# Reordering the Vector and Tensor engine steps of the per-edge MLP pipeline: count reciprocal, scan release and next-group transposes

A Trainium2 kernel in raw Bass, reviewed for correctness before it was run.

## The reference

~~~python
import numpy as np
import jax
import jax.numpy as jnp
def _softmax(x, axis=-1):
    return jax.nn.softmax(x, axis=axis)
def _gelu(x):
    return jax.nn.gelu(x, approximate=True)
def _silu(x):
    return jax.nn.silu(x)
def _sigmoid(x):
    return jax.nn.sigmoid(x)
def _layernorm(x, axis=-1, eps=1e-05):
    m = jnp.mean(x, axis=axis, keepdims=True)
    v = jnp.var(x, axis=axis, keepdims=True)
    return (x - m) / jnp.sqrt(v + eps)
def _scatter_add(tgt, idx, src, axis=0):
    return tgt.at[idx].add(src)
def _segment_sum(src, seg, n):
    return jax.ops.segment_sum(src, seg, n)
kernel_name = 'mk_gnn_preln_d2_gnn_r64_64d637'
def setup_inputs(seed: int=0):
    np.random.seed(seed)
    _w = jnp.asarray
    def _rec_inputs():
        import jax
        import jax.numpy as jnp
        _gk = jax.random.key(seed)
        x = -0.0005121 + 1.001 * jax.random.normal(jax.random.fold_in(_gk, 1), (100000, 64), jnp.float32)
        src = jax.random.randint(jax.random.fold_in(_gk, 2), (50000,), 0, 100000, jnp.int32)
        dst = jax.random.randint(jax.random.fold_in(_gk, 3), (50000,), 0, 100000, jnp.int32)
        _o = jnp.argsort(dst, stable=True)
        src = src[_o]
        dst = dst[_o]
        edge_attr_32 = -5.16925e-05 + 1.00005 * jax.random.normal(jax.random.fold_in(_gk, 13), (50000, 32), jnp.float32)
        edge_weight = jax.random.uniform(jax.random.fold_in(_gk, 15), (50000,), jnp.float32, 0.0, 0.999999)
        return (x, src, dst, edge_attr_32, edge_weight)
    x, src, dst, edge_attr_32, edge_weight = _rec_inputs()
    def _L0_gnn_setup():
        import jax, jax.numpy as jnp
        import numpy as np
        N_NODES = 50000
        N_EDGES = 12500
        D_IN = 64
        D_OUT = 64
        key = jax.random.key(seed)
        k_feat, k_src, k_dst, k_ew, k_wn, k_bn, k_ws = jax.random.split(key, 7)
        feat = jax.random.normal(k_feat, (N_NODES, D_IN), dtype=jnp.float32)
        src = jax.random.randint(k_src, (N_EDGES,), 0, N_NODES, dtype=jnp.int64)
        dst = jax.random.randint(k_dst, (N_EDGES,), 0, N_NODES, dtype=jnp.int64)
        edge_weight = jax.random.uniform(k_ew, (N_EDGES,), dtype=jnp.float32)
        W_neigh = jax.random.normal(k_wn, (D_IN, D_OUT), dtype=jnp.float32) / np.sqrt(D_IN)
        b_neigh = jax.random.normal(k_bn, (D_OUT,), dtype=jnp.float32) * 0.01
        W_self = jax.random.normal(k_ws, (D_OUT, D_IN), dtype=jnp.float32) / np.sqrt(D_IN)
        return {'feat': feat, 'src': src, 'dst': dst, 'edge_weight': edge_weight, 'W_neigh': W_neigh, 'b_neigh': b_neigh, 'W_self': W_self}
    _L0_gnn_all = _L0_gnn_setup()
    _L0_gnn_in = {k: v for k, v in _L0_gnn_all.items() if k in ('W_neigh', 'b_neigh', 'W_self')}
    del _L0_gnn_all
    def _L1_gnn_setup():
        import jax, jax.numpy as jnp
        import numpy as np
        N_NODES = 100000
        N_EDGES = 50000
        EDGE_OUT = 32
        HID = 128
        NODE_OUT = 64
        N_GRAPHS = 16
        key = jax.random.key(seed)
        ks = jax.random.split(key, 9)
        x = jax.random.normal(ks[0], (N_NODES, 64), dtype=jnp.float32)
        edge_index = jax.random.randint(ks[1], (2, N_EDGES), 0, N_NODES, dtype=jnp.int64)
        edge_attr = jax.random.normal(ks[2], (N_EDGES, EDGE_OUT), dtype=jnp.float32)
        u = jax.random.normal(ks[3], (N_GRAPHS, 1), dtype=jnp.float32)
        batch = jnp.sort(jax.random.randint(ks[4], (N_NODES,), 0, N_GRAPHS, dtype=jnp.int64))
        d_in = 3 * EDGE_OUT + 1
        W1 = jax.random.normal(ks[5], (d_in, HID), dtype=jnp.float32) / np.sqrt(d_in)
        b1 = jnp.zeros((HID,), dtype=jnp.float32)
        W2 = jax.random.normal(ks[6], (HID, NODE_OUT), dtype=jnp.float32) / np.sqrt(HID)
        b2 = jnp.zeros((NODE_OUT,), dtype=jnp.float32)
        return {'x': x, 'edge_index': edge_index, 'edge_attr': edge_attr, 'u': u, 'batch': batch, 'W1': W1, 'b1': b1, 'W2': W2, 'b2': b2}
    _L1_gnn_all = _L1_gnn_setup()
    _L1_gnn_in = {k: v for k, v in _L1_gnn_all.items() if k in ('u', 'W1', 'b1', 'W2', 'b2')}
    del _L1_gnn_all
    return {'x': x, 'src': src, 'dst': dst, 'edge_attr_32': edge_attr_32, 'edge_weight': edge_weight, 'L0_gnn_W_neigh': _L0_gnn_in['W_neigh'], 'L0_gnn_b_neigh': _L0_gnn_in['b_neigh'], 'L0_gnn_W_self': _L0_gnn_in['W_self'], 'L1_gnn_u': _L1_gnn_in['u'], 'L1_gnn_W1': _L1_gnn_in['W1'], 'L1_gnn_b1': _L1_gnn_in['b1'], 'L1_gnn_W2': _L1_gnn_in['W2'], 'L1_gnn_b2': _L1_gnn_in['b2']}
def reference(x, src, dst, edge_attr_32, edge_weight, L0_gnn_W_neigh, L0_gnn_b_neigh, L0_gnn_W_self, L1_gnn_u, L1_gnn_W1, L1_gnn_b1, L1_gnn_W2, L1_gnn_b2):
    import jax
    import jax.numpy as jnp
    def _L0_gnn_ref(feat, src, dst, edge_weight, W_neigh, b_neigh, W_self):
        import jax, jax.numpy as jnp
        import numpy as np
        N_NODES = 50000
        N_EDGES = 12500
        D_IN = 64
        D_OUT = 64
        msg = feat[src] * edge_weight[:, None]
        agg = jax.ops.segment_sum(msg, dst, num_segments=feat.shape[0])
        neigh_feat = agg @ W_neigh + b_neigh
        self_feat = feat @ W_self.T
        return neigh_feat + self_feat
    def _L1_gnn_ref(x, edge_index, edge_attr, u, batch, W1, b1, W2, b2):
        import jax, jax.numpy as jnp
        import numpy as np
        N_NODES = 100000
        N_EDGES = 50000
        EDGE_OUT = 32
        HID = 128
        NODE_OUT = 64
        N_GRAPHS = 16
        N = x.shape[0]
        row = edge_index[0]
        seg_sum = jax.ops.segment_sum(edge_attr, row, num_segments=N)
        seg_max = jax.ops.segment_max(edge_attr, row, num_segments=N)
        cnt = jax.ops.segment_sum(jnp.ones((edge_attr.shape[0], 1), edge_attr.dtype), row, num_segments=N)
        seg_mean = seg_sum / jnp.maximum(cnt, 1.0)
        seg_max = jnp.where(cnt > 0, seg_max, 0.0)
        h = jnp.concatenate([seg_sum, seg_max, seg_mean, u[batch]], axis=1)
        h = jax.nn.relu(h @ W1 + b1)
        return h @ W2 + b2
    edge_index = jnp.stack([src, dst])
    batch0 = jnp.zeros((100000,), jnp.int32)
    h = jnp.maximum(_layernorm(x, axis=-1), 0.0)
    x = x + _L0_gnn_ref(h, src, dst, edge_weight, L0_gnn_W_neigh, L0_gnn_b_neigh, L0_gnn_W_self)
    h = jnp.maximum(_layernorm(x, axis=-1), 0.0)
    x = x + _L1_gnn_ref(h, edge_index, edge_attr_32, L1_gnn_u, batch0, L1_gnn_W1, L1_gnn_b1, L1_gnn_W2, L1_gnn_b2)
    return x
_drawn_inputs = setup_inputs
def setup_inputs(seed=0):
    import zlib
    import numpy as np
    out = dict(_drawn_inputs(seed))
    spreads = {'L1_gnn_b1': (0.0, 0.1), 'L1_gnn_b2': (0.0, 0.1)}
    factors = {'L0_gnn_b_neigh': 6.786}
    for name, (base, spread) in spreads.items():
        noise = np.random.default_rng([zlib.crc32(name.encode()), seed]).standard_normal(out[name].shape)
        drawn = base * np.exp(spread * noise) if base else spread * noise
        out[name] = jnp.asarray(drawn.astype(out[name].dtype))
    for name, factor in factors.items():
        out[name] = (out[name] * factor).astype(out[name].dtype)
    return out
~~~

## The kernel before

This version passed the check below.

Parts that the change does not touch are left out, as marked.

~~~python
import math
from contextlib import ExitStack
import concourse.bass as bass
from concourse import mybir
F32 = mybir.dt.float32
BF16 = mybir.dt.bfloat16
F16 = mybir.dt.float16
I32 = mybir.dt.int32
U32 = mybir.dt.uint32
ALU = mybir.AluOpType
ACT = mybir.ActivationFunctionType
AX = mybir.AxisListType.X
P = 128
GT = 8
DIGIT = 32
FLT_MAX = 3.4028234663852886e38
EPS = 1e-5
class Own:
    def __init__(self, sem, paced):
        self.sem, self.paced, self.done, self.n, self.at, self.per = sem, paced, 0, 0, None, 0
    def fold(self):
        self.done += self.n
# ... lines 23 to 34 left out
    def skip(self):
        self.n += 1
        self.eng.sem_inc(self.sem, 1)
    def note(self, ins):
        self.n += 1
        ins.then_inc(self.sem, 1)
        value = self.done + self.n
        return value if self.at is None else self.at * self.per + value
    def __call__(self, ins):
        value = self.note(ins)
        self.eng.wait_ge(self.sem, value)
        if self.paced is not None and not isinstance(value, int):
            self.eng.sem_inc(self.paced, 1)
def graph_layers(nc, x, src, dst, attr, weight, w_neigh, b_neigh, w_self, u, w1, b1, w2, b2, out):
    N, D = x.shape
    E, DE = attr.shape
    HID = w1.shape[1]
    KU = 3 * DE
    FT = E // P
    TAIL = E - FT * P
    NW = -(-N // P)
    LASTN = N - (NW - 1) * P
    NG = 2 * (-(-(FT + 1) // (2 * GT)))
    NT = NG * GT
    FG = FT // GT
    RT = FT - FG * GT
    RE = DE + 1
    PARTS = 3
    KEY = PARTS * D // 2
    RM = KEY + 1
    LANES = DIGIT * DIGIT
    assert D == 64 and DE == 32 and HID == P and 0 < TAIL < P and NW <= LANES and FG % 2 == 0
    ctx = ExitStack()
    with ctx:
        def sb(name, shape, dt=F32):
            return ctx.enter_context(nc.sbuf_tensor(name, shape, dt))
        def sem(name):
            return ctx.enter_context(nc.semaphore(name))
        def dram(name, shape, dt=F32):
            return nc.dram_tensor(name, shape, dt, kind="Internal").ap()
        ROWS = E + P + 48
# ... lines 76 to 121 left out
        CODES = ("lane", "dst", "node")
# ... lines 123 to 175 left out
        aT = [sb(f"aT{b}", [KU, 512]) for b in range(2)]
        inv = [sb(f"inv{b}", [P, 4]) for b in range(2)]
        uT = [sb(f"uT{b}", [KU, 512]) for b in range(2)]
        part = lambda b, n, k: work[b][:, n, k:k + 4, :].rearrange("p k c -> p (k c)")
# ... lines 180 to 184 left out
        ps = [ctx.enter_context(nc.psum_tensor(f"ps{n}", [P, 512], F32)) for n in range(8)]
# ... lines 186 to 196 left out
        TRIPS = NG // 2
# ... lines 198 to 218 left out
        def rank_dve(dve, own, r, name, index):
# ... lines 220 to 222 left out
            with dve.Fori(0, TRIPS) as i:
                own.loop(i, 16)
                for b in range(2):
# ... lines 226 to 233 left out
                    own(nc.vector.tensor_copy(hist[b][:, :, 0], begin[1 - b][:, :, GT]))
                    scanned = own.note(nc.vector.tensor_tensor_scan(
                        begin[b][:, :, :].rearrange("p l k -> p (l k)"), chain_mask[:, :, :].rearrange("p l k -> p (l k)"),
                        hist[b][:, :, :].rearrange("p l k -> p (l k)"), 0.0, ALU.mult, ALU.add))
                    ranked_tiles(g + 1, 1 - b, name).then_inc(r["oh"], 1)
                    dve.wait_ge(own.sem, scanned)
                    own(nc.vector.tensor_copy(begin_p[b][:, 0, :, :], begin[b][:, :, :]))
                    nc.vector.tensor_tensor(begin_p[b][:, 1, :, :], begin[b][:, :, :], begin_p[b][:, 0, :, :],
# ... lines 242 to 295 left out
        def rank_act(act, own, r, stage=None):
# ... lines 297 to 300 left out
            def step(g, b, count):
                own.step(g, 2 + (stage is not None))
                act.wait_ge(r["h"], g + 1)
                act.sem_inc(paced["act"], 1)
# ... lines 305 to 314 left out
                act.sem_inc(r["t_used"], 1)
                if stage is not None:
                    if isinstance(g, int) and g == 0:
                        own.skip()
                    else:
# ... lines 320 to 363 left out
        def norm_scale(dve, own, b, count, scale):
            dve.wait_ge(ln["root"], count)
            own(nc.vector.reciprocal(stat[b][:, 2, :], stat[b][:, 3, :]))
            if scale is not None:
                own(nc.vector.tensor_tensor(stat[b][:, 2, :], stat[b][:, 2, :], scale, ALU.mult))
            return nc.vector.scalar_tensor_tensor(h[b][:, :, :], xc[b][:, :, :], 0.0, wide(stat[b][:, 2, :]),
# ... lines 370 to 399 left out
        ATTR_LOADS = FG // 2 + 2
        MG = FG + 1
# ... lines 402 to 407 left out
        with nc.Block() as block:
# ... lines 409 to 564 left out
            def _(pe):
                def tally(g, b, first=False, final=False):
                    pe.wait_ge(hg["oh"], g + 1)
                    for c in range(3):
                        for k in range(GT):
                            last = nc.tensor.matmul(ps[c][0:DIGIT, 0:DIGIT], oh_hi[b][:, c, k, :], oh_lo[b][:, c, k, :],
                                                    start=(first and k == 0), stop=(final and k == GT - 1))
                    last.then_inc(hg["used"], 1)
                pe.wait_ge(made["const"], 1)
# ... lines 574 to 599 left out
        with nc.Block() as block:
# ... lines 601 to 661 left out
            def _(dve):
# ... lines 663 to 669 left out
                def step(g, b, count):
# ... lines 671 to 675 left out
                    dve.sem_inc(msg["x_used"], 1)
                    if isinstance(g, int) and g == 0:
                        for _ in range(3):
                            own.skip()
# ... lines 680 to 700 left out
                    pe.wait_ge(msg["hT"], g + 1)
                    for k in range(4):
                        last = nc.tensor.matmul(ps[1 + b][:, P * k:P * k + P], hT[b][:, k, :], wn2[:, :],
                                                start=True, stop=True)
                    last.then_inc(msg["m_ps"], 1)
                with pe.Fori(0, FG // 2) as i:
                    for b in range(2):
                        step(i * 2 + b, b)
                step(FG, 0)
                pe.wait_ge(msg["row"], MG)
                with pe.If(pe.value_load(unsorted_i[0:1, 0:1], min_val=0, max_val=1) > 0):
                    rank_pe(pe, r_dst)
                with pe.Else():
                    pe.sem_inc(paced["pe"], 1)
            @block.scalar
            def _(act):
                own = own_waits(act, "act")
                def step(g, b, count):
                    norm_square(act, b, g + 1)
                    norm_root(act, b, g + 1)
                    act.wait_ge(msg["hT_ps"], g + 1)
                    evacuate_hT(b, msg["hT"])
                nc.scalar.activation(root_eps[:, :], eps_t[:, :], ACT.Sqrt)
                stage_rows(act, own, idx_lane, to_lane, 0, 0, 1)
                with act.Fori(0, FG // 2) as i:
                    own.loop(i, 2)
                    for b in range(2):
                        step(i * 2 + b, b, i + 1)
                        stage_rows(act, own, idx_lane, to_lane, i * 2 + (b + 1), 1 - b, i + (b + 1))
                    own.end(FG // 2)
                step(FG, 0, FG // 2 + 1)
                own.fold()
                done = own.done
                with act.If(act.value_load(unsorted_i[0:1, 0:1], min_val=0, max_val=1) > 0):
                    rank_act(act, own, r_dst)
                    own.fold()
                with act.Else():
                    act.sem_inc(own.sem, own.done - done)
        with nc.Block() as block:
            @block.gpsimd
            def _(pool):
                own = own_waits(pool, "pool")
                scatter_rows(pool, by_node.rearrange("p t c -> (p t) c"), to_node)
            @block.sync
            def _(sp):
                sp.dma_start(rows[:, 0:FT, :], by_lane[:, 0:FT, :]).then_inc(loaded["lane"], 16)
                sp.dma_start(rows[0:TAIL, FT, :], by_lane[0:TAIL, FT, :]).then_inc(loaded["lane"], 16)
                sp.wait_ge(loaded["lane"], 32)
            @block.vector
            def _(dve):
                own = own_waits(dve, "dve")
                dve.wait_ge(loaded["lane"], 32)
                own(nc.vector.tensor_copy(code_i[:, 0:NT], rows[:, :, DE]))
                own(nc.vector.tensor_scalar(code_i[:, :], code_i[:, :], 7, None, ALU.arith_shift_right))
                digits_of(own, "node", code_i)
                rank_dve(dve, own, r_node, "node", idx_node)
            @block.tensor
            def _(pe):
                rank_pe(pe, r_node)
            @block.scalar
            def _(act):
                own = own_waits(act, "act")
                def stage(g, b, count):
                    act.wait_ge(r_node["idx"], g + 1)
                    act.sem_inc(paced["act"], 1)
                    stage_rows(act, own, idx_node, to_node, g, b, count)
                act.wait_ge(loaded["lane"], 32)
                rank_act(act, own, r_node, stage)
        QT = 4
        QG = -(-(FT + 1) // QT)
        QR = FT - (QG - 1) * QT
        q = {n: sem(f"q_{n}") for n in ("staged", "a_ps", "a_used", "s_used", "flags", "scanned", "run", "cnt_ps", "inv",
                                        "inv_ps", "u", "sums", "h_ps", "hid", "v_ps", "row")}
        v_out = [sem(f"v_out{b}") for b in range(2)]
        assert QG % 2 == 0 and QG * QT + QT <= NT
        c_ps = [ps[4][:, QT * b:QT * b + QT] for b in range(2)]
        def over_edges(eng, step):
            step(0, 0, 1)
            step(1, 1, 1)
            with eng.Fori(0, QG // 2 - 2) as i:
                for b in range(2):
                    step(i * 2 + (2 + b), b, i + 2)
            step(QG - 2, 0, QG // 2)
            step(QG - 1, 1, QG // 2)
        with nc.Block() as block:
            @block.sync
            def _(sp):
                sp.dma_start(rows[:, 0:FT, :], by_node[:, 0:FT, :]).then_inc(loaded["node"], 16)
                sp.dma_start(rows[0:TAIL, FT, :], by_node[0:TAIL, FT, :]).then_inc(loaded["node"], 16)
                sp.wait_ge(made["node_copy"], 1)
                sp.dma_start(near_f[1:P, :], node_f[0:P - 1, :]).then_inc(loaded["shift"], 16)
                sp.dma_start(near_f[0:1, 1:NT], node_f[P - 1:P, 0:NT - 1]).then_inc(loaded["shift"], 16)
                sp.wait_ge(made["sign"], 1)
                sp.dma_start(near_f[0:P - 1, :], node_f[1:P, :]).then_inc(loaded["shift"], 16)
                sp.dma_start(near_f[P - 1:P, 0:NT - 1], node_f[0:1, 1:NT]).then_inc(loaded["shift"], 16)
                def store(g, b):
                    sp.wait_ge(q["row"], g + 1)
                    sp.sem_inc(paced["sp"], 1)
                    sp.dma_start(mlp_row[bass.ds(g * (QT * P), QT * P), :].rearrange("(t p) c -> p t c", p=P),
                                 v_row[b][:, :, :]).then_inc(v_out[b], 16)
                prime(sp, v_out)
                with sp.Fori(0, QG // 2 - 1) as i:
                    for b in range(2):
                        store(i * 2 + b, b)
                store(QG - 2, 0)
                sp.wait_ge(q["row"], QG)
                sp.dma_start(mlp_row[(QG - 1) * QT * P:FT * P, :].rearrange("(t p) c -> p t c", p=P),
                             v_row[1][:, 0:QR, :]).then_inc(v_out[1], 16)
                sp.dma_start(mlp_row[FT * P:E, :], v_row[1][0:TAIL, QR, :]).then_inc(v_out[1], 16)
                sp.wait_ge(v_out[0], 16 * (QG // 2 + 1))
                sp.wait_ge(v_out[1], 16 * (QG // 2 + 2))
            @block.gpsimd
            def _(pool):
                own = own_waits(pool, "pool")
                def stage(g, b):
                    pool.wait_ge(q["a_used"], g + 1)
                    pool.sem_inc(paced["pool"], 1)
                    nc.gpsimd.tensor_copy(
                        s_st[b][:, :, :], sign_b[:, bass.ds(g * QT, QT)].unsqueeze(2).to_broadcast([P, QT, KU]))
                    own(nc.gpsimd.tensor_copy(
                        a_st[b][:, :, 0:2 * DE].rearrange("p t (n c) -> p t n c", n=2),
                        rows[:, bass.ds(g * QT, QT), 0:DE].unsqueeze(2).to_broadcast([P, QT, 2, DE])))
                    pool.sem_inc(q["staged"], 1)
                pool.wait_ge(made["keys"], 1)
                stage(0, 0)
                with pool.Fori(0, QG // 2) as i:
                    own.loop(i, 2)
                    for b in range(2):
                        stage(i * 2 + (b + 1), 1 - b)
                    own.end(QG // 2)
            @block.vector
            def _(dve):
                own = own_waits(dve, "dve")
                own(nc.vector.memset(near_f[0:1, 0:1], -3.0))
                dve.wait_ge(loaded["node"], 32)
                own(nc.vector.tensor_copy(node_f[:, :], rows[:, :, DE]))
                dve.sem_inc(made["node_copy"], 1)
                for t in (run[1], uT[1]):
                    own(nc.vector.memset(t[:, :], 0.0))
                dve.wait_ge(loaded["shift"], 32)
                own(nc.vector.tensor_tensor(near_f[:, :], near_f[:, :], node_f[:, :], ALU.is_equal))
                own(nc.vector.tensor_scalar(sign_b[:, :], near_f[:, :], 2.0, -1.0, ALU.mult, ALU.add))
                own(nc.vector.memset(near_f[:, :], -3.0))
                dve.sem_inc(made["sign"], 1)
                dve.wait_ge(loaded["shift"], 64)
                own(nc.vector.tensor_tensor(near_f[:, :], near_f[:, :], node_f[:, :], ALU.is_equal))
                own(nc.vector.tensor_scalar(key_v[:, :], node_f[:, :], 1.0, None, ALU.add))
                own(nc.vector.tensor_tensor(near_f[:, :], near_f[:, :], key_v[:, :], ALU.mult))
                own(nc.vector.tensor_tensor(key_v[:, :], node_f[:, :], near_f[:, :], ALU.subtract))
                dve.sem_inc(made["keys"], 1)
                def mean(g, b, g1):
                    dve.wait_ge(q["inv_ps"], g1)
                    own(nc.vector.tensor_tensor(uT[b][2 * DE:KU, :], run[b][0:DE, :], ps[5][0:DE, :], ALU.mult))
                    dve.sem_inc(q["u"], 1)
                def row_value(g, b, g1, count):
                    dve.wait_ge(q["v_ps"], g1)
                    dve.wait_ge(v_out[b], count * 16)
                    nc.vector.tensor_copy(v_row[b][:, :, KEY], key_v[:, bass.ds(g * QT, QT)])
                    return own.note(nc.vector.tensor_tensor(
                        sq[:, 0:QT, :], ps[6 + b][:, 0:QT * D].rearrange("p (k c) -> p k c", c=D),
                        c0b[:, :].unsqueeze(1).to_broadcast([P, QT, D]), ALU.subtract))
                def row_parts(b, valued):
                    dve.wait_ge(own.sem, valued)
                    split(own, v_row[b][:, :, :], sq[:, 0:QT, :], rest[:, 0:QT, :]).then_inc(q["row"], 1)
                def step(g, b, count):
                    own.step(g, 8)
                    first = isinstance(g, int) and g == 0
                    c = 1 - b
                    dve.wait_ge(q["flags"], g + 1)
                    own(nc.vector.tensor_tensor_scan(run[b][:, :], keep[b][:, :], aT[b][:, :], run[c][:, 511:512],
                                                     ALU.mult, ALU.add))
                    dve.sem_inc(q["run"], 1)
                    if first:
                        own.skip()
                    else:
                        mean(g - 1, c, g)
                    maxed = own.note(nc.vector.tensor_tensor_scan(
                        uT[b][DE:2 * DE, :], cut[b][DE:2 * DE, :], aT[b][DE:2 * DE, :], uT[c][DE:2 * DE, 511:512],
                        ALU.min, ALU.max))
                    early = isinstance(g, int) and g < 2
                    if early:
                        own.skip()
                    else:
                        valued = row_value(g - 2, b, g - 1, count - 1)
                    dve.wait_ge(own.sem, maxed)
                    dve.sem_inc(q["scanned"], 1)
                    dve.wait_ge(q["cnt_ps"], g + 1)
                    own(nc.vector.reciprocal(inv[b][:, :], c_ps[b]))
                    dve.sem_inc(q["inv"], 1)
                    if early:
                        for _ in range(3):
                            own.skip()
                    else:
                        row_parts(b, valued)
                own.fold()
                over_edges(dve, step)
                own.steps_end(QG)
                mean(QG - 1, 1, QG)
                for b in range(2):
                    row_parts(b, row_value(QG - 2 + b, b, QG - 1 + b, QG // 2))
            @block.tensor
            def _(pe):
                def transposes(g, b):
                    pe.wait_ge(q["staged"], g + 1)
                    pe.wait_ge(q["s_used"], g + 1)
                    for k in range(QT):
                        nc.tensor.matmul(ps[0][0:KU, P * k:P * k + P], a_st[b][:, k, :], ident[:, :], start=True, stop=True)
                    for k in range(QT):
                        last = nc.tensor.matmul(ps[1][0:KU, P * k:P * k + P], s_st[b][:, k, :], identb[:, :],
                                                start=True, stop=True)
                    last.then_inc(q["a_ps"], 1)
                def hidden(g, b, g1):
                    pe.wait_ge(q["u"], g1)
                    pe.wait_ge(q["sums"], g1)
                    nc.tensor.matmul(ps[2 + b][:, :], w1_sb[:, :], uT[b][:, :], start=True, stop=True).then_inc(q["h_ps"], 1)
                def outer(g, b, g1):
                    pe.wait_ge(q["hid"], g1)
                    for k in range(QT):
                        last = nc.tensor.matmul(ps[6 + b][:, D * k:D * k + D], hid[b][:, P * k:P * k + P], w2_sb[:, :],
                                                start=True, stop=True)
                    last.then_inc(q["v_ps"], 1)
                def step(g, b, count):
                    pe.wait_ge(q["run"], g + 1)
                    for k in range(QT):
                        last = nc.tensor.matmul(c_ps[b][:, k:k + 1], run[b][2 * DE:2 * DE + 1, P * k:P * k + P],
                                                ones[2 * DE:2 * DE + 1, 0:1], start=True, stop=True)
                    last.then_inc(q["cnt_ps"], 1)
                    if not (isinstance(g, int) and g < 2):
                        outer(g - 2, b, g - 1)
                    if not (isinstance(g, int) and g == 0):
                        hidden(g - 1, 1 - b, g)
                    pe.wait_ge(q["inv"], g + 1)
                    for k in range(QT):
                        last = nc.tensor.matmul(ps[5][0:DE, P * k:P * k + P], inv[b][:, k:k + 1].to_broadcast([P, DE]),
                                                ident[:, :], start=True, stop=True)
                    last.then_inc(q["inv_ps"], 1)
                    if not (isinstance(g, int) and g == QG - 1):
                        transposes(g + 2, b)
                transposes(0, 0)
                transposes(1, 1)
                over_edges(pe, step)
                outer(QG - 2, 0, QG - 1)
                hidden(QG - 1, 1, QG)
                outer(QG - 1, 1, QG)
            @block.scalar
            def _(act):
                own = own_waits(act, "act")
                act.sem_inc(q["a_used"], 2)
                act.sem_inc(q["s_used"], 1)
                act.sem_inc(q["scanned"], 2)
                def evacuate(g, b):
                    act.wait_ge(q["a_ps"], g + 1)
                    act.sem_inc(paced["act"], 1)
                    act.wait_ge(q["scanned"], g + 1)
                    act.sem_inc(paced["act"], 1)
                    nc.scalar.activation(aT[b][:, :], ps[0][0:KU, :], ACT.Copy)
                    nc.scalar.activation(keep[b][:, :], ps[1][0:KU, :], ACT.Relu)
                    own(nc.scalar.activation(cut[b][DE:2 * DE, :], ps[1][DE:2 * DE, :], ACT.Copy, scale=FLT_MAX))
                    act.sem_inc(q["flags"], 1)
                    act.sem_inc(q["s_used"], 1)
                    act.sem_inc(q["a_used"], 1)
                def relu(g, b, g1):
                    act.wait_ge(q["h_ps"], g1)
                    act.sem_inc(paced["act"], 1)
                    own(nc.scalar.activation(hid[b][:, :], ps[2 + b][:, :], ACT.Relu, bias=hbias[:, :]))
                    act.sem_inc(q["hid"], 1)
                def sums(g, b):
                    act.wait_ge(q["run"], g + 1)
                    act.sem_inc(paced["act"], 1)
                    own(nc.scalar.activation(uT[b][0:DE, :], run[b][0:DE, :], ACT.Copy))
                    act.sem_inc(q["sums"], 1)
                def step(g, b, count):
                    own.step(g, 3)
                    sums(g, b)
                    if isinstance(g, int) and g == 0:
                        own.skip()
                    else:
                        relu(g - 1, 1 - b, g)
                    if isinstance(g, int) and g == QG - 1:
                        own.skip()
                    else:
                        evacuate(g + 2, b)
                evacuate(0, 0)
                evacuate(1, 1)
                own.fold()
                over_edges(act, step)
                own.steps_end(QG)
                relu(QG - 1, 1, QG)
        RING = 4
        WG = -(-NW // GT)
        WF = (N // P) // GT
        WR = N // P - WF * GT
        MEAN = -(-E * P // N)
        CH = min(P, -(-(MEAN + 4 * math.isqrt(MEAN)) // 32) * 32)
        OWN_CHUNKS = 5
        ACT_CHUNKS = GT - OWN_CHUNKS
        AHEAD = RING - 1
        assert WF == WG - 1 and (WG - 2) % RING == 0
        tables = (message, mlp_row)
        def in_rows(at, shape, dt=F32):
            size = shape[0] * shape[1] * (shape[2] if len(shape) > 2 else 1)
            flat = rows[:, :, :].rearrange("p t c -> p (t c)")[:, at:at + size]
            if dt == BF16:
                flat = flat.bitcast(BF16)
            if len(shape) == 2:
                return flat.rearrange("p (k c) -> p k c", k=shape[0])
            return flat.rearrange("p (n k c) -> p n k c", n=shape[0], k=shape[1])
        XW, MW = GT * D, 2 * GT * RM
        x_in = [in_rows(b * XW, (GT, D)) for b in range(RING)]
        y = [in_rows((RING + b) * XW, (GT, D)) for b in range(RING)]
        chunk = [in_rows(2 * RING * XW + b * MW, (2, GT, RM)) for b in range(RING)]
        parts = [in_rows(2 * RING * XW + b * MW, (2, GT, RM), BF16) for b in range(RING)]
        assert 2 * RING * XW + RING * MW <= NT * RE
        w = {n: sem(f"win_{n}") for n in ("x_short", "rows_used", "biased", "pick0", "pick1", "h", "hT_ps", "hT", "o_ps", "y")}
        x_loaded = [sem(f"win_x_loaded{b}") for b in range(RING)]
        rows_loaded = [sem(f"win_rows_loaded{b}") for b in range(RING)]
        own_loaded = [sem(f"win_own_loaded{b}") for b in range(RING)]
        stored = [sem(f"win_stored{b}") for b in range(RING)]
        def over_windows(eng, step, before=2, after=0):
            for g in range(before):
                step(g, g % RING, g // RING + 1)
            with eng.Fori(0, (WG - before - after) // RING) as i:
                for j in range(before, before + RING):
                    step(i * RING + j, j % RING, i + (j // RING + 1))
            for g in range(WG - after, WG):
                step(g, g % RING, g // RING + 1)
        def nodes_of(table, g):
            return table[bass.ds(g * (GT * P), GT * P), :].rearrange("(k p) c -> p k c", p=P)
        def last_nodes(table):
            return (table[WF * GT * P:(WF * GT + WR) * P, :].rearrange("(k p) c -> p k c", p=P), table[N - N % P:N, :])
        with nc.Block() as block:
            @block.sync
            def _(sp):
                at = [sp.alloc_register(f"at{k}") for k in range(GT)]
                def step(g, b, count):
                    sp.reg_load(at, starts[0:1, 0, bass.ds(g * GT, GT)])
                    sp.wait_ge(ln["centred"], g + (MG + 1 - RING))
                    sp.sem_inc(paced["sp"], 1)
                    sp.wait_ge(w["biased"], g + 1)
                    sp.sem_inc(paced["sp"], 1)
                    if isinstance(g, int) and g == WG - 1:
                        full, short = last_nodes(x)
                        sp.dma_start(x_in[b][0:N % P, WR, :], short).then_inc(w["x_short"], 16)
                        sp.wait_ge(w["x_short"], 16)
                        sp.dma_start(x_in[b][:, 0:WR, :], full).then_inc(x_loaded[b], 16)
                    else:
                        sp.dma_start(x_in[b][:, :, :], nodes_of(x, g)).then_inc(x_loaded[b], 16)
                    sp.wait_ge(w["rows_used"], g + 1)
                    sp.sem_inc(paced["sp"], 1)
                    for k in range(GT):
                        sp.dma_start(chunk[b][0:CH, 0, k, :], message[bass.ds(sp.snap(at[k]), CH), :]).then_inc(rows_loaded[b], 16)
                over_windows(sp, step, 1, 1)
            @block.gpsimd
            def _(pool):
                at = [pool.alloc_register(f"own_at{k}") for k in range(OWN_CHUNKS)]
                pool.sem_inc(w["biased"], RING)
                def load(g, b):
                    k0 = GT - OWN_CHUNKS
                    pool.reg_load(at, starts[0:1, 1, bass.ds(g * GT + k0, OWN_CHUNKS)])
                    pool.wait_ge(w["rows_used"], g + 1)
                    pool.sem_inc(paced["pool"], 1)
                    for k in range(OWN_CHUNKS):
                        pool.dma_start(chunk[b][0:CH, 1, k0 + k, :], mlp_row[bass.ds(pool.snap(at[k]), CH), :]).then_inc(own_loaded[b], 16)
                def step(g, b, count):
                    if not (isinstance(g, int) and g + AHEAD >= WG):
                        load(g + AHEAD, (b + AHEAD) % RING)
                    pool.wait_ge(x_loaded[b], count * 16)
                    pool.sem_inc(paced["pool"], 1)
                    pool.wait_ge(stored[b], count * 16)
                    pool.sem_inc(paced["pool"], 1)
                    nc.gpsimd.tensor_tensor(y[b][:, :, :], x_in[b][:, :, :], biasb[:, :].unsqueeze(1).to_broadcast([P, GT, D]),
                                            ALU.add).then_inc(w["biased"], 1)
                for g in range(AHEAD):
                    load(g, g)
                over_windows(pool, step, 0, 2 + RING)
            @block.vector
            def _(dve):
                own = own_waits(dve, "dve")
                def finish(g, b, g1):
                    dve.wait_ge(w["o_ps"], g1)
                    dve.wait_ge(w["biased"], g1 + RING)
                    nc.vector.tensor_tensor(y[b][:, :, :], y[b][:, :, :], ps[4 + b][:, :].rearrange("p (k c) -> p k c", c=D),
                                            ALU.add).then_inc(w["y"], 1)
                def one_hot(n, c):
                    nc.vector.tensor_tensor(pick[c][0:CH, n, :, :], iota_n[0:CH, :].unsqueeze(1).to_broadcast([CH, GT, P]),
                                            near[c][0:CH, n, :].unsqueeze(2).to_broadcast([CH, GT, P]),
                                            ALU.is_equal).then_inc(w[f"pick{n}"], 1)
                def step(g, b, count):
                    own.step(g, 4)
                    c = b % 2
                    dve.wait_ge(x_loaded[b], count * 16)
                    norm_centre(own, c, x_in[b])
                    dve.wait_ge(rows_loaded[b], count * (16 * (2 * GT - OWN_CHUNKS)))
                    dve.wait_ge(own_loaded[b], count * (16 * OWN_CHUNKS))
                    own(nc.vector.tensor_tensor(
                        near[c][0:CH, :, :], chunk[b][0:CH, :, :, KEY],
                        first_of[0:CH, bass.ds(g * GT, GT)].unsqueeze(1).to_broadcast([CH, 2, GT]), ALU.subtract))
                    one_hot(0, c)
                    norm_sum(dve, c, g + (MG + 1))
                    if not (isinstance(g, int) and g < 2):
                        finish(g - 2, (b - 2) % RING, g - 1)
                    one_hot(1, c)
                    norm_scale(dve, own, c, g + (MG + 1), None).then_inc(w["h"], 1)
                own.fold()
                over_windows(dve, step)
                own.steps_end(WG)
                for g in (WG - 2, WG - 1):
                    finish(g, g % RING, g + 1)
            @block.tensor
            def _(pe):
                pe.sem_inc(w["rows_used"], RING)
                def selves(g, b):
                    pe.wait_ge(w["hT"], g + 1)
                    for k in range(4):
                        last = nc.tensor.matmul(ps[4 + b][:, P * k:P * k + P], hT[b % 2][:, k, :], wsT2[:, :],
                                                start=False, stop=(k == 3))
                    last.then_inc(w["o_ps"], 1)
                def step(g, b, count):
                    for n in range(2):
                        if n == 1 and not (isinstance(g, int) and g == 0):
                            selves(g - 1, (b - 1) % RING)
                        pe.wait_ge(w[f"pick{n}"], g + 1)
                        for k in range(GT):
                            for part in range(PARTS):
                                last = nc.tensor.matmul(
                                    ps[4 + b][:, D * k:D * k + D], pick[b % 2][0:CH, n, k, :], parts[b][0:CH, n, k, D * part:D * part + D],
                                    start=(n == 0 and k == 0 and part == 0), stop=False)
                    last.then_inc(w["rows_used"], 1)
                    pe.wait_ge(w["h"], g + 1)
# ... lines 1130 to 1133 left out
            def _(act):
                prime(act, stored)
                def store(g, b, g1):
                    act.wait_ge(w["y"], g1)
                    act.sem_inc(paced["act"], 1)
                    if isinstance(g, int) and g == WG - 1:
                        full, short = last_nodes(out)
                        act.dma_start(full, y[b][:, 0:WR, :]).then_inc(stored[b], 16)
# ... lines 1142 to 1151 left out
                def step(g, b, count):
                    norm_square(act, b % 2, g + (MG + 1))
                    norm_root(act, b % 2, g + (MG + 1))
                    if not (isinstance(g, int) and g + AHEAD >= WG):
                        load(g + AHEAD, (b + AHEAD) % RING)
                    if not (isinstance(g, int) and g < 2):
                        store(g - 2, (b - 2) % RING, g - 1)
                    act.wait_ge(w["hT_ps"], g + 1)
# ... lines 1160 to 1233 left out
_INS = ['x', 'src', 'dst', 'edge_attr_32', 'edge_weight', 'L0_gnn_W_neigh', 'L0_gnn_b_neigh', 'L0_gnn_W_self',
        'L1_gnn_u', 'L1_gnn_W1', 'L1_gnn_b1', 'L1_gnn_W2', 'L1_gnn_b2']
_OUTS = [((100000, 64), 'float32')]
def kernel(**inputs):
# ... lines 1238 to 1243 left out
    for name in _INS:
        a = _np.ascontiguousarray(inputs[name])
        arrays[f"in_{name}_dram"] = a
        args.append(nc.dram_tensor(f"in_{name}_dram", a.shape, _mybir.dt.from_np(a.dtype), kind="ExternalInput").ap())
    for i, (shape, dtype) in enumerate(_OUTS):
        dt = _mybir.dt.from_np(_np.dtype(dtype))
        args.append(nc.dram_tensor(f"out_{i}_dram", shape, dt, kind="ExternalOutput").ap())
# ... lines 1251 to 1254 left out
~~~

## The change

In the edge MLP block, the change shortens the chain from the count matmuls through the reciprocal to the broadcast of the inverse counts. VectorE now takes the reciprocal straight after the running-max scan and publishes `scanned` and `inv` before it subtracts the constant from an older group's output rows. TensorE issues the transposes of group g+2 before it waits for `inv`, so that it has work while VectorE computes the reciprocal. The arithmetic and the number of counted instructions per step stay the same.

~~~diff
--- before.py
+++ after.py
@@ -877,17 +877,18 @@
                     maxed = own.note(nc.vector.tensor_tensor_scan(
                         uT[b][DE:2 * DE, :], cut[b][DE:2 * DE, :], aT[b][DE:2 * DE, :], uT[c][DE:2 * DE, 511:512],
                         ALU.min, ALU.max))
                     early = isinstance(g, int) and g < 2
+                    dve.wait_ge(q["cnt_ps"], g + 1)
+                    inverted = own.note(nc.vector.reciprocal(inv[b][:, :], c_ps[b]))
+                    dve.wait_ge(own.sem, maxed)
+                    dve.sem_inc(q["scanned"], 1)
+                    dve.wait_ge(own.sem, inverted)
+                    dve.sem_inc(q["inv"], 1)
                     if early:
                         own.skip()
                     else:
                         valued = row_value(g - 2, b, g - 1, count - 1)
-                    dve.wait_ge(own.sem, maxed)
-                    dve.sem_inc(q["scanned"], 1)
-                    dve.wait_ge(q["cnt_ps"], g + 1)
-                    own(nc.vector.reciprocal(inv[b][:, :], c_ps[b]))
-                    dve.sem_inc(q["inv"], 1)
                     if early:
                         for _ in range(3):
                             own.skip()
                     else:
@@ -928,15 +929,15 @@
                     if not (isinstance(g, int) and g < 2):
                         outer(g - 2, b, g - 1)
                     if not (isinstance(g, int) and g == 0):
                         hidden(g - 1, 1 - b, g)
+                    if not (isinstance(g, int) and g == QG - 1):
+                        transposes(g + 2, b)
                     pe.wait_ge(q["inv"], g + 1)
                     for k in range(QT):
                         last = nc.tensor.matmul(ps[5][0:DE, P * k:P * k + P], inv[b][:, k:k + 1].to_broadcast([P, DE]),
                                                 ident[:, :], start=True, stop=True)
                     last.then_inc(q["inv_ps"], 1)
-                    if not (isinstance(g, int) and g == QG - 1):
-                        transposes(g + 2, b)
                 transposes(0, 0)
                 transposes(1, 1)
                 over_edges(pe, step)
                 outer(QG - 2, 0, QG - 1)
~~~

## The check

The check is the build for the chip, then a run in the instruction-level simulator with its race detector on. The run must end, and the outputs must be finite and agree with the reference within bounds. The ways it can end:

A. it passes
B. a data race: two accesses to the same memory (SBUF, PSUM or DRAM) that nothing orders, a PSUM bank conflict among them
C. a semaphore race: a wait that different increments can meet, or an increment or clear that is not ordered with a wait and can change what the wait sees
D. deadlock or hang: instructions wait on each other for ever, whether the build finds the cycle, the simulator stops, or the run times out
E. NaN or inf turns up in an output or on the way
F. wrong values: finite, but they differ from the reference by more than the check allows
G. a read of memory that was never written or still holds another tile's data, or an access out of bounds
H. the build refuses the kernel: no space, an operand or instruction that the hardware rules do not allow, or a check of the builder such as low-precision accumulation
I. the chip stops the program with an error

## The review, before the run

Group g uses buffer b = g % 2, and c = 1 − b.

**Deadlock, the main risk of moving a wait.** PE step g now blocks in `transposes(g + 2, b)` before it issues the inverse broadcast.
- That call needs `s_used` ≥ g+3. The semaphore starts at 1, so evacuate(g+1) must be done, which is in ACT step g−1.
- Evacuate(g+1) needs `a_ps` ≥ g+2, from the transposes in PE step g−1. It also needs `scanned` ≥ g+2; after the initial 2, that is DVE step g−1's increment.
- That increment now also waits for `cnt_ps` ≥ g, which is signalled at the head of PE step g−1.
- Earlier in ACT step g−1, `relu(g-2)` needs hidden(g−2), also in PE step g−1 and ahead of its transposes.
- `staged` ≥ g+3 needs Pool's stage(g+2), which needs `a_used` ≥ g+3, so evacuate(g) in ACT step g−2.

Every dependency lies in an earlier step, so there is no cycle.

At the start, transposes(2) in step 0 needs `s_used` = 3 and `staged` = 3. Both come from the prologue's evacuate(0) and evacuate(1). At the end, transposes(QG) runs in step QG−2 and is matched by Pool's extra stage and ACT's evacuate(QG); step QG−1 skips it on both engines.

On DVE, `mean(g - 1, c, g)` needs `inv_ps` ≥ g from PE step g−1. `row_value` needs outer(g−2), which PE still issues before the transposes.

**`own.sem` counts.** Each step still counts 8: run scan, mean, max scan, reciprocal, row value and three in `split` (inferred from the three matching skips). The order is now maxed, inverted, valued. The wait for `maxed` happens with the reciprocal outstanding, but both increments come from one in-order engine. The old code had the same form with `valued` outstanding. In steps 0 and 1 the skip now comes after the wait for `inverted`, so its immediate increment can no longer stand in for the scan's.

**aT, keep, cut.** ACT overwrites them in evacuate(g+2) after `scanned` ≥ g+3. DVE gives that only after the run scan's `own` wait and `dve.wait_ge(own.sem, maxed)`. Safe.

**ps[0], ps[1].** PE rewrites them only after `s_used`, which follows evacuate's completed reads. ACT may now read them while PE writes ps[5], a different bank.

**ps[4].** Both halves of `c_ps` share this bank. Count matmul g+1 waits for `run` ≥ g+2, which DVE gives after it has waited for `inverted` in step g. No collision.

**ps[5] and inv.** PE's write for g waits for `inv` ≥ g+1, published after mean(g−1) has read the bank. inv[b] is rewritten in step g, after mean(g−2) in step g−1 waited for the matmul that read it.

**ps[6+b].** `inv` no longer implies that the row value has been read. The next writer, outer(g), sits in PE step g+2 behind `run` ≥ g+3. DVE reaches that only after step g's `row_parts` waited for `valued`. Safe.

**uT.** The max scan of g+2 overwrites what hidden(g) reads. DVE first waits in mean(g+1) for `inv_ps` ≥ g+2, and hidden(g) precedes that broadcast in PE step g+1. ACT's `sums` write follows `relu(g)`, which waited for `h_ps`.

**run.** Scan g+2 waits for `flags` ≥ g+3. ACT raises it after sums(g); count matmul g was covered by `cnt_ps`, and mean(g) precedes on DVE.

**sq, rest, v_row.** Their relative order on DVE is unchanged, and `v_out` still guards the rows being stored.

**Operands and numerics.** No instruction's operands, dtype or shape changes. The reciprocal overlaps the max scan only in time; inv and c_ps are disjoint from uT, cut and aT.

The place that deserves the least trust is the transposes ahead of `pe.wait_ge(q["inv"], g + 1)`, with `scanned` now behind `cnt_ps`. The trace above closes it.

A 93%, B 2.5%, C 1.5%, D 2%, E 0.2%, F 0.4%, G 0.2%, H 0.1%, I 0.1%.

Forecast: A

## The result

The version passed the check.

## An earlier try

An earlier version of this change failed with a data race:

~~~text
RaceCondition: Single-core race (core 0)
WRITE(aT0) without proper synchronization with prior op READ(aT0) which is DVE instruction #2469, but this WRITE is only synchronized with DVE instructions through #2468.
Prior Instruction I-2747 : DVE TensorScalarPtr out=[dt.float32@uT0_set+16384:[[512, 32], [1, 512]]] in=[dt.float32@work0_set+66560:[[2048, 32], [1, 512]], dt.float32@uT1_set+16895:[[512, 32], [1, 1]], dt.float32@aT0_set+16384:[[512, 32], [1, 512]]] op0=AluOpType.min reverse0=False op1=AluOpType.max reverse1=False apply_transpose=False is_tensor_scalar_addr=False is_scalar_tensor_tensor=True is_tensor_tensor_scan=True negate_second_output=False  update:S[own_dve]++1
Current Instruction I-3220 : ACT Activation out=[dt.float32@aT0_set:[[512, 96], [1, 512]]] in=[dt.float32@ps0_set:[[512, 96], [1, 512]], 0, 1, 0] func=ActivationFunctionType.Copy 
~~~

From that version to this one:

~~~diff
--- before.py
+++ after.py
@@ -872,27 +872,28 @@
                     dve.sem_inc(q["run"], 1)
                     if first:
                         own.skip()
                     else:
                         mean(g - 1, c, g)
                     maxed = own.note(nc.vector.tensor_tensor_scan(
                         uT[b][DE:2 * DE, :], cut[b][DE:2 * DE, :], aT[b][DE:2 * DE, :], uT[c][DE:2 * DE, 511:512],
                         ALU.min, ALU.max))
                     early = isinstance(g, int) and g < 2
+                    dve.wait_ge(q["cnt_ps"], g + 1)
+                    inverted = own.note(nc.vector.reciprocal(inv[b][:, :], c_ps[b]))
+                    dve.wait_ge(own.sem, maxed)
+                    dve.sem_inc(q["scanned"], 1)
+                    dve.wait_ge(own.sem, inverted)
+                    dve.sem_inc(q["inv"], 1)
                     if early:
                         own.skip()
                     else:
                         valued = row_value(g - 2, b, g - 1, count - 1)
-                    dve.wait_ge(own.sem, maxed)
-                    dve.sem_inc(q["scanned"], 1)
-                    dve.wait_ge(q["cnt_ps"], g + 1)
-                    own(nc.vector.reciprocal(inv[b][:, :], c_ps[b]))
-                    dve.sem_inc(q["inv"], 1)
                     if early:
                         for _ in range(3):
                             own.skip()
                     else:
                         row_parts(b, valued)
                 own.fold()
                 over_edges(dve, step)
                 own.steps_end(QG)
                 mean(QG - 1, 1, QG)
~~~

## Which parts matter

Each of these was run through the same check:

- the change without its part at lines 881 to 881 (from `if early:`) of the kernel before: was refused by the build ("AssertionError: (7, 8) /   line 891, in _: over_edges(dve, step) /   line 779, in over_edges: step(1, 1, 1)")
- the change without its part at lines 885 to 889 (from `dve.wait_ge(own.sem, maxed)`) of the kernel before: was refused by the build ("AssertionError: (9, 8) /   line 902, in _: over_edges(dve, step) /   line 779, in over_edges: step(1, 1, 1)")
- the change without its part at lines 932 to 932 (from `pe.wait_ge(q["inv"], g + 1)`) of the kernel before: deadlocked ("DeadlockException: Deadlock detected! / simulate(): machine quiescent with 22 timeline(s) still parked — deadlock: /   core 0 I-2617: parked on SemWait { wait: SyncWait { sync_type: semaphore, id: 217, ant_name: Some("q_row"), wait_mode: sem_ge_reg, wait_value: None, wait_reg: Some("SP_tmp_2614") }, receive_overhead_ns: 0 }")

## Why

**The early skip is the place that decides.** In steps 0 and 1 there is no row value to compute, so DVE calls `own.skip()`. That call runs `self.eng.sem_inc(self.sem, 1)`, an increment tied to no engine instruction.

Count from d, the value of `own.sem` on entering step 0. The run scan brings it to d+1 and is waited for. The skip in place of `mean` makes it d+2. The max scan is noted, so `maxed` is d+3.

- **Old order:** the early skip comes next and makes the value d+3 while the scan may still be running. `dve.wait_ge(own.sem, maxed)` then passes, and `scanned` goes from its initial 2 to 3. That is the value evacuate(2) needs before it writes aT[0].
- **New order:** after the max scan comes the reciprocal, so `inverted` is d+4. Both waits stand before the skip. Only the scan and the reciprocal can raise the value from d+2, and the scan is issued first on the same engine.

Step 1 has the same counts, with a real `mean` in place of the first skip.

**Why the kernel before passed with the weak wait.** `evacuate` also waits for `a_ps`. In the old PE order, transposes(2) stood behind `pe.wait_ge(q["inv"], g + 1)`. DVE raised `inv` after `own(nc.vector.reciprocal(...))`, which waits for d+5. Reaching d+5 requires both the scan's and the reciprocal's increments. That second path kept ACT away from aT[0] until the scan had finished.

**The earlier try removed only that second path.** It moved the transposes ahead of the `inv` wait and kept the old DVE order. The detector reported ACT's write of aT0 against the max scan's read, synchronised only through the DVE instruction before it. Among max scans that use aT0, the skip follows directly only in `step(0, 0, 1)`. The instruction numbers themselves are not counted out here. The version that adds the DVE reorder passes, so with the transposes moved up, the old DVE order fails the check and the new one passes it.

**The moved PE wait makes no cycle.** In code order, transposes(g+2) in PE step g wait for `s_used` from evacuate(g+1), which is in ACT step g−1. They also wait for `staged`, which goes back to evacuate(g) in ACT step g−2. Evacuate(g+1) needs `scanned` from DVE step g−1, which now follows the count matmuls at the head of PE step g−1. All holders stand earlier.

**The other buffers.** ps[4] is safe because count matmul g+1 waits for `run`, which DVE raises after waiting for `inverted` of step g. ps[5] is rewritten only after `inv`, which follows `mean` on DVE.

**What the part-out runs show.**
- Leaving out the inserted DVE lines gave `(7, 8)`, and keeping the old DVE lines beside the new ones gave `(9, 8)`. They show that an assertion at build time holds the step to eight counts; they test no ordering.
- Leaving out the inserted transposes, with the old ones gone too, leaves PE with transposes(0) and (1) only. In code order, ACT's evacuate(2) in step 0 comes before DVE's step 2, which comes before SP's first store. ACT waits for a third `a_ps` that nobody gives, DVE step 2 waits for `flags` from ACT, and SP waits for `q_row` from DVE. Only the SP wait is printed.

**Not settled.** The DVE reorder without the PE move is not run. No run isolates the wait for `maxed` with the reciprocal outstanding; it rests on in-order completion and on the pass. No timing is shown, so any gain in speed is open.

## On a chip

The wait for `maxed` while the reciprocal is outstanding relies on two VectorE instructions completing in issue order; the Trainium skill's TensorE page calls the VectorE queue strict FIFO, which speaks of the queue and not of completion, and nothing shown ran on a chip. Whether the new order shortens a step there is also open, since no timing is shown.

## The review in hindsight

The forecast was right. The deciding step was: "In steps 0 and 1 the skip now comes after the wait for `inverted`, so its immediate increment can no longer stand in for the scan's." That is the mechanism behind the race of the earlier try, and the review read it from `skip` and the new line order alone.

Its deadlock trace also held. It placed each holder in an earlier step and checked the start and the end of the loop.

There is one real weakness, of emphasis. The review did not ask why the kernel before passed with that skip directly in front of the wait for `maxed`. The answer is that the transposes stood behind `inv`, which implied that the scan had finished, and the PE half of the change takes exactly that away. Putting the two facts together would have shown that the PE half depends on the DVE half.

Instead the paragraph on `aT`, `keep` and `cut` calls the buffers safe without linking to the skip, and the place of least trust is argued as a deadlock question. The count of eight, which the review marked as inferred, is borne out by the build-time assertions `(7, 8)` and `(9, 8)`.

## What to carry to other kernels

When an instruction is moved ahead of a wait, list everything that wait implied, including orderings for other engines; the earlier try lost one that had been covering a weak wait elsewhere. Where a counting semaphore gets filler increments from the sequencer, check that none lies between a counted instruction and the wait for its value, because the filler can meet the wait first. Do this for the peeled first and last steps separately, since fillers may exist only there, as they do in this block: on VectorE in steps 0 and 1, on ScalarE in steps 0 and QG−1.
